# Half-tile pipelining of the first six layernorm tiles, with a reordered load and warm-up schedule in the opening phase

A Trainium2 kernel in raw Bass for eight cores, reviewed for correctness before it was run.

## The reference

~~~python
import numpy as np
import jax
import jax.numpy as jnp
def _softmax(x, axis=-1):
    return jax.nn.softmax(x, axis=axis)
def _gelu(x):
    return jax.nn.gelu(x, approximate=True)
def _silu(x):
    return jax.nn.silu(x)
def _sigmoid(x):
    return jax.nn.sigmoid(x)
def _layernorm(x, axis=-1, eps=1e-5):
    m = jnp.mean(x, axis=axis, keepdims=True)
    v = jnp.var(x, axis=axis, keepdims=True)
    return (x - m) / jnp.sqrt(v + eps)
def _scatter_add(tgt, idx, src, axis=0):
    return tgt.at[idx].add(src)
def _segment_sum(src, seg, n):
    return jax.ops.segment_sum(src, seg, n)
kernel_name = 'mk_seq_preln_d1_jaxref_1024_ff8b7b'
def setup_inputs(seed: int = 0):
    np.random.seed(seed)
    _w = jnp.asarray
    def _L0_attn_setup():
        import jax, jax.numpy as jnp
        import numpy as np
        D = 1024
        key = jax.random.key(seed)
        k0, k1, k2, k3 = jax.random.split(key, 4)
        x = jax.random.normal(k0, (4, 2048, D), dtype=jnp.float32)
        Wk = jax.random.normal(k1, (D, D), dtype=jnp.float32) * 0.02
        Wq = jax.random.normal(k2, (D, D), dtype=jnp.float32) * 0.02
        Wv = jax.random.normal(k3, (D, D), dtype=jnp.float32) * 0.02
        return {'x': x, 'Wk': Wk, 'Wq': Wq, 'Wv': Wv}
    _L0_attn_in = _L0_attn_setup()
    def _L0_ffn_setup():
        import jax, jax.numpy as jnp
        import numpy as np
        B, S, IN, OUT = (4, 8192, 1024, 1024)
        EPS = 1e-06
        def _xla_quantized_matmul(x2d, weight_q, weight_scale):
            amax = jnp.max(jnp.abs(x2d), axis=-1, keepdims=True)
            x_scale = jnp.maximum(amax, EPS) / 127.0
            x_q = jnp.clip(jnp.round(x2d / x_scale), -128, 127).astype(jnp.int8)
            acc = jax.lax.dot_general(x_q, weight_q, (((1,), (1,)), ((), ())), preferred_element_type=jnp.int32)
            return acc.astype(jnp.float32) * x_scale * weight_scale[None, :]
        key = jax.random.key(seed)
        k1, k2, k3, k4 = jax.random.split(key, 4)
        x = jax.random.normal(k1, (B, S, IN), dtype=jnp.float32)
        weight_q = jax.random.randint(k2, (OUT, IN), -128, 128, dtype=jnp.int32).astype(jnp.int8)
        weight_scale = jax.random.uniform(k3, (OUT,), dtype=jnp.float32, minval=0.001, maxval=0.01)
        bias = jax.random.normal(k4, (OUT,), dtype=jnp.float32) * 0.01
        return {'x': x, 'weight_q': weight_q, 'weight_scale': weight_scale, 'bias': bias}
    _L0_ffn_in = _L0_ffn_setup()
    _d = {
        "L0_attn_x": _L0_attn_in["x"],
        "L0_attn_Wk": _L0_attn_in["Wk"],
        "L0_attn_Wq": _L0_attn_in["Wq"],
        "L0_attn_Wv": _L0_attn_in["Wv"],
        "L0_ffn_weight_q": _L0_ffn_in["weight_q"],
        "L0_ffn_weight_scale": _L0_ffn_in["weight_scale"],
        "L0_ffn_bias": _L0_ffn_in["bias"],
    }
    _x0 = _d["L0_attn_x"]
    _d["L0_attn_x"] = jax.random.normal(jax.random.fold_in(jax.random.key(seed), 1), (8, 2048, 1024), dtype=_x0.dtype)
    del _x0
    return _d
def reference(L0_attn_x, L0_attn_Wk, L0_attn_Wq, L0_attn_Wv, L0_ffn_weight_q, L0_ffn_weight_scale, L0_ffn_bias):
    def _L0_attn_ref(x, Wk, Wq, Wv):
        import jax, jax.numpy as jnp
        import numpy as np
        D = 1024
        K = x @ Wk
        Q = x @ Wq
        V = x @ Wv
        N = Q.shape[-2]
        d = K.shape[-1]
        scores = jnp.einsum('bnd,bmd->bnm', Q, K) / jnp.sqrt(jnp.float32(d))
        causal = jnp.tril(jnp.ones((N, N), dtype=bool))
        scores = jnp.where(causal[None, :, :], scores, -jnp.inf)
        attn = jax.nn.softmax(scores, axis=-1)
        return attn @ V
    def _L0_ffn_ref(x, weight_q, weight_scale, bias):
        import jax, jax.numpy as jnp
        import numpy as np
        B, S, IN, OUT = (4, 8192, 1024, 1024)
        EPS = 1e-06
        def _xla_quantized_matmul(x2d, weight_q, weight_scale):
            amax = jnp.max(jnp.abs(x2d), axis=-1, keepdims=True)
            x_scale = jnp.maximum(amax, EPS) / 127.0
            x_q = jnp.clip(jnp.round(x2d / x_scale), -128, 127).astype(jnp.int8)
            acc = jax.lax.dot_general(x_q, weight_q, (((1,), (1,)), ((), ())), preferred_element_type=jnp.int32)
            return acc.astype(jnp.float32) * x_scale * weight_scale[None, :]
        orig_shape = x.shape
        x2d = x.reshape(-1, orig_shape[-1])
        out = _xla_quantized_matmul(x2d, weight_q, weight_scale)
        out = out.reshape(*orig_shape[:-1], out.shape[-1])
        out = out + bias
        return out
    x = L0_attn_x
    x = x + _L0_attn_ref(_layernorm(x, axis=-1), L0_attn_Wk, L0_attn_Wq, L0_attn_Wv)
    x = x + _L0_ffn_ref(_layernorm(x, axis=-1), L0_ffn_weight_q, L0_ffn_weight_scale, L0_ffn_bias)
    return x
~~~

## The kernel before

This version passed the check below.

~~~python
import numpy as np
import ml_dtypes
from contextlib import ExitStack
import concourse.bass as bass
import concourse.mybir as mybir
from concourse.bass_utils import run_bass_kernel_spmd
F32 = mybir.dt.float32
BF16 = mybir.dt.bfloat16
I8 = mybir.dt.int8
AF = mybir.ActivationFunctionType
ALU = mybir.AluOpType
AX = mybir.AxisListType
S, D = 2048, 1024
NT = S // 128
KC = D // 128
C_RND = 12582912.0
NEG_MASK = -1.0e30
LN_EPS = 1e-5
Q_EPS = 1e-6
NQB = 6
NV = 2 * NT
NM = 2 * KC
NQ = 2 * KC
NF = 2 * KC
FPT = 4
NX = 6
NT0 = 4
NTA = 6
ORDER = [t for z in range(NT // 2) for t in (NT - 1 - z, z)]
LAGA = 2
LAG = 4
LATE = NT - LAG - 1
NTP = NT - 2
SEMS = (
    "d_ident", "d_wqt", "d_mask", "d_wsb", "d_bb",
    "d_wv0", "d_wv1", "d_wv2", "d_wv3", "d_wv4", "d_wv5", "d_wv6", "d_wv7", "d_wq0", "d_wq1", "d_wq2", "d_wq3",
    "d_wk0", "d_wk1", "d_wk2", "d_wk3",
    "d_x0", "d_x1", "d_x2", "d_x3", "d_x4", "d_x5",
    "d_xr0", "d_xr1", "d_y0", "d_y1", "d_AT0", "d_AT1", "d_xqT0", "d_xqT1",
    "s_eps", "s_bn", "s_stat", "s_ln", "s_rstd", "s_xn",
    "s_trx", "s_xnT0", "s_xnT", "s_grp", "s_evV", "s_evW", "s_evF0", "s_evF",
    "s_sc", "s_max", "s_bias", "s_exp", "s_lsum", "s_linv",
    "s_av", "s_x1", "s_x1b",
    "s_bn2", "s_stat2", "s_negm2", "s_ln2", "s_rstd2", "s_nmr2", "s_xn1",
    "s_amax", "s_xsc", "s_inv", "s_xqf", "s_rnd", "s_trq", "s_xqT", "s_xqTl",
    "s_ffn", "s_t2", "s_out", "s_outl", "s_cst",
)
def build_nc():
    nc = bass.Bass("TRN2", target_bir_lowering=False,
                   dynamic_dma_scratch_size=8192)
    x_h = nc.dram_tensor("x", [S, D], F32, kind="ExternalInput").ap()
    wqT_h = nc.dram_tensor("wqT", [D, D], F32, kind="ExternalInput").ap()
    wkT_h = nc.dram_tensor("wkT", [D, D], F32, kind="ExternalInput").ap()
    wv_h = nc.dram_tensor("wv", [D, D], F32, kind="ExternalInput").ap()
    wqt_h = nc.dram_tensor("wqt", [D, D], I8, kind="ExternalInput").ap()
    wsb_h = nc.dram_tensor("wsb", [128, D], F32, kind="ExternalInput").ap()
    bb_h = nc.dram_tensor("bb", [128, D], F32, kind="ExternalInput").ap()
    mask_h = nc.dram_tensor("mask", [128, 128], BF16, kind="ExternalInput").ap()
    ident_h = nc.dram_tensor("ident", [128, 128], BF16, kind="ExternalInput").ap()
    y_h = nc.dram_tensor("y", [S, D], F32, kind="ExternalOutput").ap()
    off = [(nc.sbuf_base + 31) & ~31]
    def at(name, shape, dtype):
        nbytes = int(np.prod(shape[1:])) * mybir.dt.size(dtype)
        nbytes = (nbytes + 31) & ~31
        h = nc.alloc_sbuf_tensor_at(name, shape, dtype, offset=off[0])
        off[0] += nbytes
        return h
    ident = at("ident_sb", [128, 128], BF16)
    mask = at("mask_sb", [128, 128], BF16)
    st1 = [at(f"st1_{i}", [128, 32], F32) for i in range(4)]
    eps = at("eps", [128, 8], F32)
    st3 = [at(f"st3_{i}", [128, 32], F32) for i in range(6)]
    wsb = at("wsb_sb", [128, D], F32)
    bb = at("bb_sb", [128, D], F32)
    xr = [at(f"xr{i}", [128, D], F32) for i in range(2)]
    xnT = at("xnT", [128, KC * S], BF16)
    Vt = at("Vt", [128, NT * D], BF16)
    R = off[0]
    wqTs = at("wqT_sb", [128, KC * D], BF16)
    wkTs = at("wkT_sb", [128, KC * D], BF16)
    off[0] = R
    QT = at("QT", [128, KC * S], BF16)
    R = off[0]
    wvs = at("wv_sb", [128, KC * D], BF16)
    off[0] = R
    wqt = at("wqt_sb", [128, KC * D], BF16)
    Wm = at("Wm", [128, KC * D], BF16)
    R = off[0]
    xbuf = [at(f"xbuf{i}", [128, D], F32) for i in range(NX)]
    xnbuf = [at(f"xnbuf{i}", [128, D], BF16) for i in range(3)]
    p12_top = off[0]
    off[0] = R
    A_sb = [at(f"A_sb{i}", [128, S], BF16) for i in range(2)]
    AT_sb = [at(f"AT_sb{i}", [128, NT, 128], BF16) for i in range(2)]
    x1 = [at(f"x1_{i}", [128, D], F32) for i in range(2)]
    x1b = [at(f"x1b{i}", [128, D], F32) for i in range(4)]
    xn1 = at("xn1", [128, D], F32)
    xqf = at("xqf", [128, D], F32)
    xq = [at(f"xq{i}", [128, D], BF16) for i in range(2)]
    xqT = [at(f"xqT{i}", [128, KC, 128], BF16) for i in range(2)]
    t2 = at("t2", [128, D], F32)
    outf = [at(f"outf{i}", [128, D], F32) for i in range(2)]
    top = max(off[0], p12_top)
    assert top <= nc.sbuf_top, f"SBUF overflow: {top} > {nc.sbuf_top}"
    nc.sbuf_base = top
    psBF = nc.alloc_psum_tensor("psBF", [128, 2048], BF16)
    psF1 = nc.alloc_psum_tensor("psF1", [128, 1024], F32)
    psF2 = nc.alloc_psum_tensor("psF2", [128, 1024], F32)
    psF3 = nc.alloc_psum_tensor("psF3", [128, 1024], F32)
    def psT(par):
        return psBF[:, par * 1024:(par + 1) * 1024]
    def psQ(b):
        t_ = (psF1, psF2, psF3)[b // 2]
        return t_[:, (b % 2) * 512:(b % 2 + 1) * 512]
    psS = (psF1, psF2)
    psMM = psF3
    psFF = psBF[:].bitcast(F32)
    psTQ = [psMM[:].bitcast(BF16)[:, 0:1024], psMM[:].bitcast(BF16)[:, 1024:2048]]
    def psFFN(j, sl):
        t_ = {LATE + 1: psF2[:], LATE + 2: psF1[:], NT - 1: psMM[:]}.get(j, psFF)
        return t_[:, sl * 512:(sl + 1) * 512]
    def xn1_of(h):
        return xn1[:] if h < NT - 1 else A_sb[0][:].bitcast(F32)
    def xqf_of(h):
        return xqf[:] if h < NT - 1 else A_sb[1][:].bitcast(F32)
    def x1b_of(h):
        return x1b[h % 4] if h < NT - 1 else xr[(NT - 2) % 2]
    def t2_of(j):
        if j in (LATE + 1, NT - 1):
            return AT_sb[1][:].rearrange("p c r -> p (c r)").bitcast(F32)
        return xn1[:] if j == LATE + 2 else t2[:]
    def xqT_of(j):
        return AT_sb[0][:, 0:KC, :] if j == NTP - 1 else xqT[j % 2][:]
    groups = [("v", t, sl) for sl in range(2) for t in range(NT0)]
    groups += [("v", t, sl) for t in range(NT0, NT) for sl in range(2)]
    groups += [("m", ac, sl) for sl in range(2) for ac in range(KC)]
    groups += [("q", c, b4) for b4 in (3, 0, 2, 1) for c in range(KC)]
    def grp_dst(kind, c, b4):
        if kind == "v":
            return Vt[:, c * D + b4 * 512: c * D + (b4 + 1) * 512]
        if kind == "m":
            return Wm[:, c * D + b4 * 512: c * D + (b4 + 1) * 512]
        return QT[:, c * S + b4 * 512: c * S + (b4 + 1) * 512]
    def grp_ops(kind, c, b4, kc):
        if kind == "v":
            return (xnT[:, kc * S + c * 128: kc * S + (c + 1) * 128],
                    wvs[:, (b4 * KC + kc) * 512: (b4 * KC + kc + 1) * 512])
        if kind == "m":
            return (wqTs[:, kc * D + c * 128: kc * D + (c + 1) * 128],
                    wkTs[:, kc * D + b4 * 512: kc * D + (b4 + 1) * 512])
        return (Wm[:, kc * D + c * 128: kc * D + (c + 1) * 128],
                xnT[:, kc * S + b4 * 512: kc * S + (b4 + 1) * 512])
    def halves(i):
        nch = ORDER[i] + 1
        return [(lo, min(lo + 8, nch)) for lo in range(0, nch, 8)]
    def nhalf(i):
        return sum(len(halves(n)) for n in range(i + 1))
    def half_left(i, k):
        for n in range(i - 1, -1, -1):
            if len(halves(n)) > k:
                return nhalf(n - 1) + k + 1
        return 0
    def wide(i):
        return sum(len(halves(n)) == 2 for n in range(i + 1))
    with ExitStack() as ctx:
        e = ctx.enter_context
        sem = {s: e(nc.semaphore(s)) for s in SEMS}
        def wait(eng, name, n):
            if n > 0:
                eng.wait_ge(sem[name], n)
        def wait_x(eng, t):
            eng.wait_ge(sem[f"d_x{t % NX}"], 16 * (t // NX + 1))
        def sync_program(sy):
            sy.dma_start(ident[:], ident_h).then_inc(sem["d_ident"], 16)
            for t in range(NT):
                if t in (4, 5):
                    sy.wait_ge(sem[f"d_wv{(4, 6)[t - 4]}"], 16)
                if t >= NX:
                    sy.wait_ge(sem["s_xn"], t - NX + 1)
                sy.dma_start(xbuf[t % NX][:], x_h[t * 128:(t + 1) * 128, :]).then_inc(
                    sem[f"d_x{t % NX}"], 16)
            sy.wait_ge(sem["d_wk3"], 16)
            sy.dma_start(mask[:], mask_h).then_inc(sem["d_mask"], 16)
            sy.dma_start(wsb[:], wsb_h).then_inc(sem["d_wsb"], 16)
            sy.dma_start(bb[:], bb_h).then_inc(sem["d_bb"], 16)
            for it in range(NT + LAG + 1):
                i, r, m, j = it, it - 1, it - LAGA - 1, it - LAG - 1
                if 0 <= r < NT:
                    tr = ORDER[r]
                    if r >= 2:
                        sy.wait_ge(sem["s_x1"], 2 * (r - 1))
                    sy.dma_start(xr[r % 2][:], x_h[tr * 128:(tr + 1) * 128, :]).then_inc(
                        sem[f"d_xr{r % 2}"], 16)
                if 0 <= m < NTP:
                    sy.wait_ge(sem["s_rnd"], m + 1)
                    if m == NTP - 1:
                        sy.wait_ge(sem["s_av"], 2 * (NT - 1))
                    elif m >= 2:
                        sy.wait_ge(sem["s_ffn"], 2 * (m - 1))
                    sy.dma_start_transpose(xqT_of(m), xq[m % 2][:]).then_inc(
                        sem[f"d_xqT{m % 2}"], 16)
                if 0 <= j < NT - 1:
                    tj = ORDER[j]
                    sy.wait_ge(sem["s_out"], j + 1)
                    sy.dma_start(y_h[tj * 128:(tj + 1) * 128, :], outf[j % 2][:]).then_inc(
                        sem[f"d_y{j % 2}"], 16)
                if i < NT:
                    nch = ORDER[i] + 1
                    sy.wait_ge(sem["s_exp"], nhalf(i))
                    if i >= 2:
                        sy.wait_ge(sem["s_av"], 2 * (i - 1))
                    sy.dma_start_transpose(AT_sb[i % 2][:, 0:nch, :],
                                           A_sb[i % 2][:, 0:nch * 128]).then_inc(
                        sem[f"d_AT{i % 2}"], 16)
            tj = ORDER[NT - 1]
            for sl in range(2):
                cols = slice(sl * 512, (sl + 1) * 512)
                sy.wait_ge(sem["s_outl"], sl + 1)
                sy.dma_start(y_h[tj * 128:(tj + 1) * 128, cols],
                             t2_of(NT - 1)[:, cols]).then_inc(sem[f"d_y{(NT - 1) % 2}"], 16)
            sy.wait_ge(sem["d_y0"], 16 * (NT // 2))
            sy.wait_ge(sem["d_y1"], 16 * (NT // 2 + 1))
        def gpsimd_program(g):
            def load_pair(w_sb, w_dram, p, name):
                g.dma_start(
                    w_sb[:, 2 * p * D:(2 * p + 2) * D].rearrange("p (c d) -> p c d", d=D),
                    w_dram[p * 256:(p + 1) * 256, :].rearrange("(c p) d -> p c d", p=128)
                ).then_inc(sem[name], 16)
            for p in range(8):
                g.dma_start(wvs[:, p * D:(p + 1) * D],
                            wv_h[p * 128:(p + 1) * 128, :]).then_inc(sem[f"d_wv{p}"], 16)
            wait_x(g, NT0 + 1)
            for p in range(4):
                load_pair(wqTs, wqT_h, p, f"d_wq{p}")
                load_pair(wkTs, wkT_h, p, f"d_wk{p}")
            g.wait_ge(sem["s_grp"], NV)
            g.dma_start(wqt[:].rearrange("p (c d) -> p c d", d=D),
                        wqt_h.rearrange("(c p) d -> p c d", p=128)).then_inc(sem["d_wqt"], 16)
            g.wait_ge(sem["d_bb"], 16)
            def add_bias(h):
                g.wait_ge(sem["s_x1"], 2 * (h + 1))
                if 4 <= h < NT - 1:
                    g.wait_ge(sem["s_out"], h - 3)
                g.tensor_add(x1b_of(h)[:], x1[h % 2][:], bb[:]).then_inc(sem["s_x1b"], 1)
            def add_out(j):
                g.wait_ge(sem["s_t2"], 2 * (j + 1))
                g.wait_ge(sem["s_x1b"], j + 1)
                if j >= 2:
                    g.wait_ge(sem[f"d_y{j % 2}"], 16 * (j // 2))
                g.tensor_add(outf[j % 2][:], t2_of(j), x1b_of(j)[:]).then_inc(sem["s_out"], 1)
            for i in range(LAGA, NT):
                add_bias(i - LAGA)
                if 0 <= i - LAG < LATE:
                    add_out(i - LAG)
            add_bias(NT - 2)
            add_bias(NT - 1)
            for j in range(LATE, NT - 1):
                add_out(j)
        def tensor_program(te):
            def transposes(t):
                te.wait_ge(sem["s_xn"], t + 1)
                wait(te, "s_xnT0", min(t - 1, NTA))
                wait(te, "s_xnT", t - 1 - NTA)
                for c in range(KC):
                    ins = te.transpose(psT(t % 2)[:, c * 128:(c + 1) * 128],
                                       xnbuf[t % 3][:, c * 128:(c + 1) * 128], ident[:])
                ins.then_inc(sem["s_trx"], 1)
            def bank_free(g):
                if g >= NQB:
                    if g - NQB < NV:
                        te.wait_ge(sem["s_evV"], g - NQB + 1)
                    else:
                        te.wait_ge(sem["s_evW"], g - NQB - NV + 1)
            def group(g):
                bank_free(g)
                for kc in range(KC):
                    lhsT, rhs = grp_ops(*groups[g], kc)
                    ins = te.matmul(psQ(g % NQB), lhsT, rhs, start=(kc == 0),
                                    stop=(kc == KC - 1))
                ins.then_inc(sem["s_grp"], 1)
            def six_groups(g0, names):
                for kc in range(KC):
                    if kc % 2 == 0:
                        for name in names:
                            te.wait_ge(sem[f"{name}{kc // 2}"], 16)
                    for g in range(g0, g0 + NQB):
                        if kc == 0:
                            bank_free(g)
                        lhsT, rhs = grp_ops(*groups[g], kc)
                        ins = te.matmul(psQ(g % NQB), lhsT, rhs, start=(kc == 0),
                                        stop=(kc == KC - 1))
                        if kc == KC - 1:
                            ins.then_inc(sem["s_grp"], 1)
            def idle_turns(n):
                for _ in range(n):
                    te.matmul(psQ(NQB - 1)[:, 0:128], ident[:], ident[:], start=True, stop=True)
            def first_values(sl, q, tiles):
                te.wait_ge(sem[f"d_wv{sl * 4 + q}"], 16)
                for t in tiles:
                    te.wait_ge(sem["s_xnT0"], t + 1)
                    g = sl * NT0 + t
                    if q == 0:
                        bank_free(g)
                    for kc in (2 * q, 2 * q + 1):
                        lhsT, rhs = grp_ops("v", t, sl, kc)
                        ins = te.matmul(psQ(g % NQB), lhsT, rhs, start=(kc == 0),
                                        stop=(kc == KC - 1))
                    if q == 3:
                        ins.then_inc(sem["s_grp"], 1)
            te.wait_ge(sem["d_ident"], 16)
            idle_turns(75)
            transposes(0)
            idle_turns(16)
            first_values(0, 0, (0,))
            idle_turns(18)
            first_values(0, 1, (0,))
            transposes(1)
            idle_turns(15)
            first_values(0, 0, (1,))
            first_values(0, 1, (1,))
            idle_turns(8)
            transposes(2)
            first_values(0, 2, (0, 1))
            first_values(0, 3, (0, 1))
            for q in range(4):
                first_values(0, q, (2,))
            transposes(3)
            first_values(1, 0, (0, 1, 2))
            first_values(1, 1, (0, 1, 2))
            for q in range(4):
                first_values(0, q, (3,))
            first_values(1, 0, (3,))
            first_values(1, 1, (3,))
            first_values(1, 2, (0, 1, 2, 3))
            first_values(1, 3, (0, 1))
            transposes(4)
            first_values(1, 3, (2, 3))
            for t in range(NT0, NT):
                if t < NTA:
                    te.wait_ge(sem["s_xnT0"], t + 1)
                else:
                    te.wait_ge(sem["s_xnT"], t + 1 - NTA)
                group(2 * t)
                if t + 1 < NT:
                    transposes(t + 1)
                group(2 * t + 1)
            six_groups(NV, ["d_wq", "d_wk"])
            for g in range(NV + NQB, NV + NM):
                group(g)
            te.wait_ge(sem["s_evW"], NM // 2)
            for g in range(NV + NM, NV + NM + NQ):
                if g == NV + NM + KC // 2:
                    te.wait_ge(sem["s_evW"], NM)
                group(g)
            def late_queries(f):
                if 2 <= f < FPT + 2:
                    te.wait_ge(sem["s_evF0"], f - 1)
                elif f >= 2:
                    te.wait_ge(sem["s_evF"], f - 1 - FPT)
                for kc in range(KC):
                    lhsT, rhs = grp_ops(*groups[NV + NM + NQ + f], kc)
                    ins = te.matmul(psFF[:, (f % 2) * 512:(f % 2 + 1) * 512], lhsT, rhs,
                                    start=(kc == 0), stop=(kc == KC - 1))
                ins.then_inc(sem["s_grp"], 1)
            def scores(i):
                ti = ORDER[i]
                for k, (lo, hi) in enumerate(halves(i)):
                    if i == 0:
                        te.wait_ge(sem["s_evW"], NM + NQ - 2 + 2 * k)
                    wait(te, "s_exp", half_left(i, k))
                    nb = (hi - lo) * 128
                    for kc in range(KC):
                        for b in range(0, nb, 512):
                            n = min(512, nb - b)
                            masked = lo + (b + n) // 128 == ti + 1
                            c0 = kc * S + lo * 128 + b
                            ins = te.matmul(psS[k][:, b:b + n],
                                            QT[:, kc * S + ti * 128: kc * S + (ti + 1) * 128],
                                            xnT[:, c0:c0 + n], start=(kc == 0),
                                            stop=(kc == KC - 1 and not masked))
                    if hi == ti + 1:
                        ins = te.matmul(psS[k][:, nb - 128:nb], ident[:], mask[:],
                                        start=False, stop=True)
                    ins.then_inc(sem["s_sc"], 1)
            def attend(h):
                nch = ORDER[h] + 1
                te.wait_ge(sem[f"d_AT{h % 2}"], 16 * (h // 2 + 1))
                for sl in range(2):
                    wait(te, "s_x1", 2 * (h - 1) + sl + 1)
                    for jj in range(nch):
                        ins = te.matmul(psMM[:, sl * 512:(sl + 1) * 512],
                                        AT_sb[h % 2][:, jj, :],
                                        Vt[:, jj * D + sl * 512: jj * D + (sl + 1) * 512],
                                        start=(jj == 0), stop=(jj == nch - 1))
                    ins.then_inc(sem["s_av"], 1)
            def feed_forward(j, sl, kcs=range(KC)):
                if kcs[0] == 0:
                    if j < NTP:
                        te.wait_ge(sem[f"d_xqT{j % 2}"], 16 * (j // 2 + 1))
                    else:
                        te.wait_ge(sem["s_xqT" if j == NTP else "s_xqTl"], 1)
                    if j <= LATE:
                        wait(te, "s_t2", 2 * (j - 1) + sl + 1)
                    elif j == NTP:
                        te.wait_ge(sem["s_t2"], 2 * LATE + sl + 1)
                    elif j < NTP:
                        te.wait_ge(sem["s_exp"], nhalf(NT - 1))
                for kc in kcs:
                    ins = te.matmul(psFFN(j, sl), xqT_of(j)[:, kc, :],
                                    wqt[:, kc * D + sl * 512: kc * D + (sl + 1) * 512],
                                    start=(kc == 0), stop=(kc == KC - 1))
                if kcs[-1] == KC - 1:
                    ins.then_inc(sem["s_ffn"], 1)
            def transpose_q(j):
                te.wait_ge(sem["s_x1"], 2 * NT)
                te.wait_ge(sem["s_rnd"], j + 1)
                for c in range(KC):
                    ins = te.transpose(psTQ[j - NTP][:, c * 128:(c + 1) * 128],
                                       xq[j % 2][:, c * 128:(c + 1) * 128], ident[:])
                ins.then_inc(sem["s_trq"], 1)
            te.wait_ge(sem["d_mask"], 16)
            te.wait_ge(sem["d_wqt"], 16)
            for i in range(NT):
                h, j = i - LAGA, i - LAG
                scores(i)
                if h >= 0:
                    attend(h)
                for f in range(i * FPT, min((i + 1) * FPT, NF)):
                    late_queries(f)
                if j == 0:
                    te.wait_ge(sem["s_evF"], NF - FPT)
                if 0 <= j < LATE:
                    feed_forward(j, 0)
                    feed_forward(j, 1)
            feed_forward(LATE, 0)
            attend(NT - 2)
            attend(NT - 1)
            feed_forward(LATE, 1)
            feed_forward(NTP - 2, 0)
            feed_forward(NTP - 2, 1)
            feed_forward(NTP - 1, 0)
            feed_forward(NTP - 1, 1, range(0, KC // 2))
            transpose_q(NT - 2)
            feed_forward(NTP - 1, 1, range(KC // 2, KC))
            feed_forward(NT - 2, 0)
            transpose_q(NT - 1)
            feed_forward(NT - 2, 1)
            feed_forward(NT - 1, 0)
            feed_forward(NT - 1, 1)
        def vector_program(v):
            v.memset(eps[:, 0:1], LN_EPS).then_inc(sem["s_eps"], 1)
            v.memset(eps[:, 2:3], C_RND).then_inc(sem["s_cst"], 1)
            v.memset(eps[:, 3:4], -C_RND).then_inc(sem["s_cst"], 1)
            def stats(t):
                stt = st1[t % 4]
                wait_x(v, t)
                for k in range(2):
                    v.bn_stats(stt[:, 6 * k:6 * k + 6],
                               xbuf[t % NX][:, k * 512:(k + 1) * 512]).then_inc(sem["s_bn"], 1)
                v.wait_ge(sem["s_bn"], 2 * t + 2)
                v.bn_aggr(stt[:, 12:14], stt[:, 0:12]).then_inc(sem["s_stat"], 1)
            def normalize(t):
                stt = st1[t % 4]
                v.wait_ge(sem["s_rstd"], t + 1)
                wait(v, "s_trx", t - 2)
                v.tensor_scalar(xnbuf[t % 3][:], xbuf[t % NX][:], stt[:, 12:13], stt[:, 17:18],
                                ALU.subtract, ALU.mult).then_inc(sem["s_xn"], 1)
            def copy_out(t):
                v.wait_ge(sem["s_trx"], t + 1)
                v.tensor_copy(
                    xnT[:].rearrange("p (c s) -> p c s", s=S)[:, :, t * 128:(t + 1) * 128],
                    psBF[:].rearrange("p (q c u) -> p q c u", q=2, u=128)[:, t % 2]
                ).then_inc(sem["s_xnT"], 1)
            for t in range(NT):
                stats(t)
                if t > NTA:
                    copy_out(t - 1)
                normalize(t)
            copy_out(NT - 1)
            for n, (kind, c, b4) in enumerate(groups[NV:NV + NM + NQ]):
                v.wait_ge(sem["s_grp"], NV + n + 1)
                v.tensor_copy(grp_dst(kind, c, b4), psQ((NV + n) % NQB)).then_inc(sem["s_evW"], 1)
            def row_max(i):
                stt = st3[i % 6]
                hv = halves(i)
                for k, (lo, hi) in enumerate(hv):
                    v.wait_ge(sem["s_sc"], nhalf(i - 1) + k + 1)
                    v.reduce_max(stt[:, k:k + 1], psS[k][:, 0:(hi - lo) * 128],
                                 axis=AX.X).then_inc(sem["s_max"], 1)
                v.wait_ge(sem["s_max"], nhalf(i))
                if len(hv) == 2:
                    v.tensor_scalar(stt[:, 2:3], stt[:, 0:1], stt[:, 1:2], -1.0 / 32.0,
                                    ALU.max, ALU.mult).then_inc(sem["s_bias"], 1)
                else:
                    v.tensor_scalar(stt[:, 2:3], stt[:, 0:1], -1.0 / 32.0, None,
                                    ALU.mult).then_inc(sem["s_bias"], 1)
            def row_sum(i):
                stt = st3[i % 6]
                v.wait_ge(sem["s_exp"], nhalf(i))
                if len(halves(i)) == 2:
                    v.tensor_scalar(stt[:, 4:5], stt[:, 4:5], stt[:, 5:6], None,
                                    ALU.add).then_inc(sem["s_lsum"], 1)
                    v.wait_ge(sem["s_lsum"], wide(i))
                v.reciprocal(stt[:, 6:7], stt[:, 4:5]).then_inc(sem["s_linv"], 1)
            def round_rows(m):
                v.wait_ge(sem["s_xqf"], m + 1)
                if m >= 2:
                    v.wait_ge(sem[f"d_xqT{m % 2}"], 16 * (m // 2))
                v.tensor_scalar(xq[m % 2][:], xqf_of(m), C_RND, C_RND,
                                ALU.add, ALU.subtract).then_inc(sem["s_rnd"], 1)
            def residual(h, sls=(0, 1)):
                hst = st3[h % 6]
                v.wait_ge(sem[f"d_xr{h % 2}"], 16 * (h // 2 + 1))
                v.wait_ge(sem["s_linv"], h + 1)
                wait(v, "s_x1b", h - 1)
                wait(v, "s_xn1", h - 1)
                for sl in sls:
                    cols = slice(sl * 512, (sl + 1) * 512)
                    v.wait_ge(sem["s_av"], 2 * h + sl + 1)
                    v.scalar_tensor_tensor(x1[h % 2][:, cols], psMM[:, cols], hst[:, 6:7],
                                           xr[h % 2][:, cols], ALU.mult,
                                           ALU.add).then_inc(sem["s_x1"], 1)
            def residual_stats(h):
                hst = st3[h % 6]
                for sl in range(2):
                    v.wait_ge(sem["s_x1"], 2 * h + sl + 1)
                    v.bn_stats(hst[:, 8 + 6 * sl:14 + 6 * sl],
                               x1[h % 2][:, sl * 512:(sl + 1) * 512]).then_inc(sem["s_bn2"], 1)
                v.wait_ge(sem["s_bn2"], 2 * h + 2)
                v.bn_aggr(hst[:, 20:22], hst[:, 8:20]).then_inc(sem["s_stat2"], 1)
                v.wait_ge(sem["s_stat2"], h + 1)
                v.tensor_scalar(hst[:, 22:23], hst[:, 20:21], -1.0, None,
                                ALU.mult).then_inc(sem["s_negm2"], 1)
            def scale_out(j, sl):
                cols = slice(sl * 512, (sl + 1) * 512)
                v.wait_ge(sem["d_wsb"], 16)
                if j <= LATE:
                    wait(v, "s_out", j)
                elif j == LATE + 1:
                    v.wait_ge(sem["s_av"], 2 * NT)
                elif j == LATE + 2:
                    v.wait_ge(sem["s_xqf"], NT - 1)
                else:
                    v.wait_ge(sem["s_out"], j - 2)
                v.wait_ge(sem["s_ffn"], 2 * j + sl + 1)
                v.scalar_tensor_tensor(t2_of(j)[:, cols], psFFN(j, sl), st3[j % 6][:, 27:28],
                                       wsb[:, cols], ALU.mult,
                                       ALU.mult).then_inc(sem["s_t2"], 1)
            def abs_max(h):
                v.wait_ge(sem["s_xn1"], h + 1)
                v.reduce_max(st3[h % 6][:, 26:27], xn1_of(h), axis=AX.X,
                             apply_absolute_value=True).then_inc(sem["s_amax"], 1)
            def scales(h):
                hst = st3[h % 6]
                v.wait_ge(sem["s_amax"], h + 1)
                v.tensor_scalar(hst[:, 27:28], hst[:, 26:27], Q_EPS, 1.0 / 127.0,
                                ALU.max, ALU.mult).then_inc(sem["s_xsc"], 1)
                v.wait_ge(sem["s_xsc"], h + 1)
                v.reciprocal(hst[:, 28:29], hst[:, 27:28]).then_inc(sem["s_inv"], 1)
            def quant_scale(h):
                abs_max(h)
                scales(h)
            def add_last(sl):
                j = NT - 1
                cols = slice(sl * 512, (sl + 1) * 512)
                v.wait_ge(sem["s_t2"], 2 * j + sl + 1)
                v.wait_ge(sem["s_x1b"], j + 1)
                v.tensor_add(t2_of(j)[:, cols], t2_of(j)[:, cols],
                             x1b_of(j)[:, cols]).then_inc(sem["s_outl"], 1)
            def copy_queries(f):
                v.wait_ge(sem["s_grp"], NV + NM + NQ + f + 1)
                v.tensor_copy(grp_dst(*groups[NV + NM + NQ + f]),
                              psFF[:, (f % 2) * 512:(f % 2 + 1) * 512]).then_inc(sem["s_evF0"], 1)
            for i in range(NT):
                h, m, j = i - LAGA, i - LAGA - 1, i - LAG
                row_max(i)
                if i == 0:
                    for f in range(FPT):
                        copy_queries(f)
                if m >= 0:
                    round_rows(m)
                if h >= 0:
                    residual(h)
                    residual_stats(h)
                row_sum(i)
                if 0 <= j < LATE:
                    scale_out(j, 0)
                    scale_out(j, 1)
                if 0 <= h < NT - LAGA - 1:
                    quant_scale(h)
            scale_out(LATE, 0)
            residual(NT - 2, (0,))
            abs_max(NT - 3)
            residual(NT - 2, (1,))
            scales(NT - 3)
            residual_stats(NT - 2)
            residual(NT - 1)
            residual_stats(NT - 1)
            quant_scale(NT - 2)
            scale_out(LATE, 1)
            quant_scale(NT - 1)
            scale_out(LATE + 1, 0)
            v.wait_ge(sem["s_trq"], 1)
            v.wait_ge(sem["s_ffn"], 2 * (NT - 3))
            v.tensor_copy(xqT_of(NT - 2).rearrange("p c r -> p (c r)"),
                          psTQ[0]).then_inc(sem["s_xqT"], 1)
            scale_out(LATE + 1, 1)
            for j in (LATE + 2, NT - 2, NT - 1):
                scale_out(j, 0)
                scale_out(j, 1)
            add_last(0)
            add_last(1)
        def scalar_program(s):
            s.wait_ge(sem["s_eps"], 1)
            s.activation(eps[:, 1:2], eps[:, 0:1], AF.Exp)
            def rstd(t):
                stt = st1[t % 4]
                s.wait_ge(sem["s_stat"], t + 1)
                s.activation(stt[:, 16:17], stt[:, 13:14], AF.Ln,
                             bias=eps[:, 0:1]).then_inc(sem["s_ln"], 1)
                s.wait_ge(sem["s_ln"], t + 1)
                s.activation(stt[:, 17:18], stt[:, 16:17], AF.Exp,
                             scale=-0.5).then_inc(sem["s_rstd"], 1)
            def copy_values(gs):
                for g in gs:
                    s.wait_ge(sem["s_grp"], g + 1)
                    s.copy(grp_dst(*groups[g]), psQ(g % NQB)).then_inc(sem["s_evV"], 1)
            def copy_out(t):
                s.wait_ge(sem["s_trx"], t + 1)
                s.copy(xnT[:].rearrange("p (c s) -> p c s", s=S)[:, :, t * 128:(t + 1) * 128],
                       psBF[:].rearrange("p (q c u) -> p q c u", q=2, u=128)[:, t % 2]
                       ).then_inc(sem["s_xnT0"], 1)
            for t in range(NT0):
                rstd(t)
                if t < NT0 - 1:
                    copy_out(t)
            copy_values((0, 1))
            copy_out(NT0 - 1)
            copy_values((2, 3))
            rstd(NT0)
            copy_values((4, 5))
            copy_out(NT0)
            rstd(NT0 + 1)
            copy_values((6, 7))
            copy_out(NT0 + 1)
            rstd(NT0 + 2)
            for t in range(NT0, NT):
                copy_values((2 * t, 2 * t + 1))
                if t + 3 < NT:
                    rstd(t + 3)
            def scale_rows(m):
                s.wait_ge(sem["s_inv"], m + 1)
                wait(s, "s_rnd", m)
                s.activation(xqf_of(m), xn1_of(m), AF.Identity,
                             scale=st3[m % 6][:, 28:29]).then_inc(sem["s_xqf"], 1)
            def scale_round(m):
                s.wait_ge(sem["s_inv"], m + 1)
                s.wait_ge(sem["s_cst"], 2)
                s.wait_ge(sem["s_rnd"], m)
                if m == NT - 1:
                    s.wait_ge(sem["d_AT1"], 16 * (NT // 2))
                s.activation(xqf_of(m), xn1_of(m), AF.Identity, scale=st3[m % 6][:, 28:29],
                             bias=eps[:, 2:3]).then_inc(sem["s_xqf"], 1)
                s.wait_ge(sem["s_xqf"], m + 1)
                s.wait_ge(sem[f"d_xqT{m % 2}"], 16 * (min(m, NTP) // 2))
                s.activation(xq[m % 2][:], xqf_of(m), AF.Identity,
                             bias=eps[:, 3:4]).then_inc(sem["s_rnd"], 1)
            def exps(i):
                stt = st3[i % 6]
                s.wait_ge(sem["s_bias"], i + 1)
                if i >= 2:
                    s.wait_ge(sem[f"d_AT{i % 2}"], 16 * (i // 2))
                for k, (lo, hi) in enumerate(halves(i)):
                    s.activation(A_sb[i % 2][:, lo * 128:hi * 128], psS[k][:, 0:(hi - lo) * 128],
                                 AF.Exp, scale=1.0 / 32.0, bias=stt[:, 2:3],
                                 accum_out=stt[:, 4 + k:5 + k]).then_inc(sem["s_exp"], 1)
            def normalize2(h):
                hst = st3[h % 6]
                s.wait_ge(sem["s_stat2"], h + 1)
                s.activation(hst[:, 23:24], hst[:, 21:22], AF.Ln,
                             bias=eps[:, 0:1]).then_inc(sem["s_ln2"], 1)
                s.wait_ge(sem["s_ln2"], h + 1)
                s.activation(hst[:, 24:25], hst[:, 23:24], AF.Exp,
                             scale=-0.5).then_inc(sem["s_rstd2"], 1)
                s.wait_ge(sem["s_rstd2"], h + 1)
                s.wait_ge(sem["s_negm2"], h + 1)
                s.activation(hst[:, 25:26], hst[:, 22:23], AF.Identity,
                             scale=hst[:, 24:25]).then_inc(sem["s_nmr2"], 1)
                s.wait_ge(sem["s_nmr2"], h + 1)
                if h < NT - 1:
                    wait(s, "s_xqf", h)
                else:
                    s.wait_ge(sem["d_AT0"], 16 * (NT // 2))
                s.activation(xn1_of(h), x1[h % 2][:], AF.Identity, scale=hst[:, 24:25],
                             bias=hst[:, 25:26]).then_inc(sem["s_xn1"], 1)
            def copy_queries(f):
                s.wait_ge(sem["s_grp"], NV + NM + NQ + f + 1)
                s.copy(grp_dst(*groups[NV + NM + NQ + f]),
                       psFF[:, (f % 2) * 512:(f % 2 + 1) * 512]).then_inc(sem["s_evF"], 1)
            for i in range(NT):
                h, m = i - LAGA, i - LAGA - 1
                if m >= 0:
                    scale_rows(m)
                exps(i)
                late = range(i * FPT, min((i + 1) * FPT, NF)) if i > 0 else ()
                for f in late[:FPT // 2]:
                    copy_queries(f)
                if h >= 0:
                    normalize2(h)
                for f in late[FPT // 2:]:
                    copy_queries(f)
            scale_round(NT - 3)
            normalize2(NT - 2)
            normalize2(NT - 1)
            scale_round(NT - 2)
            scale_round(NT - 1)
            s.wait_ge(sem["s_trq"], 2)
            s.wait_ge(sem["s_ffn"], 2 * (LATE + 1))
            s.copy(xqT_of(NT - 1).rearrange("p c r -> p (c r)"),
                   psTQ[1]).then_inc(sem["s_xqTl"], 1)
        block = e(nc.Block())
        block.sync(sync_program)
        block.gpsimd(gpsimd_program)
        block.tensor(tensor_program)
        block.vector(vector_program)
        block.scalar(scalar_program)
    return nc
_NC_CACHE = None
def _get_nc():
    global _NC_CACHE
    if _NC_CACHE is None:
        _NC_CACHE = build_nc()
    return _NC_CACHE
def kernel(L0_attn_x, L0_attn_Wk, L0_attn_Wq, L0_attn_Wv,
           L0_ffn_weight_q, L0_ffn_weight_scale, L0_ffn_bias):
    x = np.ascontiguousarray(np.asarray(L0_attn_x, dtype=np.float32))
    wkT = np.ascontiguousarray(np.asarray(L0_attn_Wk, dtype=np.float32).T)
    wqT = np.ascontiguousarray(np.asarray(L0_attn_Wq, dtype=np.float32).T)
    wv = np.ascontiguousarray(np.asarray(L0_attn_Wv, dtype=np.float32).reshape(
        4, 2, 128, 2, 512).transpose(3, 0, 2, 1, 4).reshape(D, D))
    wqt = np.ascontiguousarray(np.asarray(L0_ffn_weight_q).T)
    wsb = np.ascontiguousarray(np.broadcast_to(
        np.asarray(L0_ffn_weight_scale, dtype=np.float32)[None, :], (128, D)))
    bb = np.ascontiguousarray(np.broadcast_to(
        np.asarray(L0_ffn_bias, dtype=np.float32)[None, :], (128, D)))
    r = np.arange(128)
    mask = np.where(r[:, None] >= r[None, :], 0.0, NEG_MASK).astype(ml_dtypes.bfloat16)
    ident = np.eye(128).astype(ml_dtypes.bfloat16)
    nc = _get_nc()
    in_maps = [dict(x=x[b], wqT=wqT, wkT=wkT, wv=wv, wqt=wqt,
                    wsb=wsb, bb=bb, mask=mask, ident=ident) for b in range(8)]
    res = run_bass_kernel_spmd(nc, in_maps, core_ids=list(range(8)))
    out = np.stack([np.asarray(res.results[b]["y"]) for b in range(8)], axis=0)
    return out.astype(np.float32)
~~~

## The change

The change shortens the opening of the kernel by handling each of the first NTA = 6 input tiles in two halves: normalize, transpose and copy-out each signal per 512 columns, so the first value projections can start after half a tile. Each half gets its own PSUM bank of psBF, and `pieces(n)` translates tile counts into the new semaphore counts. The x tile 0 load now goes ahead of the identity and of the value weights. The warm-up matmuls, the early value groups and the ScalarE and VectorE order are rearranged to match.

~~~diff
--- before.py
+++ after.py
@@ -167,19 +167,22 @@
         sem = {s: e(nc.semaphore(s)) for s in SEMS}
         def wait(eng, name, n):
             if n > 0:
                 eng.wait_ge(sem[name], n)
+        def pieces(n):
+            return n + min(n, NTA)
         def wait_x(eng, t):
             eng.wait_ge(sem[f"d_x{t % NX}"], 16 * (t // NX + 1))
         def sync_program(sy):
-            sy.dma_start(ident[:], ident_h).then_inc(sem["d_ident"], 16)
             for t in range(NT):
-                if t in (4, 5):
-                    sy.wait_ge(sem[f"d_wv{(4, 6)[t - 4]}"], 16)
+                if NT0 <= t < NT0 + 3:
+                    sy.wait_ge(sem[f"d_wv{(1, 4, 6)[t - NT0]}"], 16)
                 if t >= NX:
-                    sy.wait_ge(sem["s_xn"], t - NX + 1)
+                    sy.wait_ge(sem["s_xn"], pieces(t - NX + 1))
                 sy.dma_start(xbuf[t % NX][:], x_h[t * 128:(t + 1) * 128, :]).then_inc(
                     sem[f"d_x{t % NX}"], 16)
+                if t == 0:
+                    sy.dma_start(ident[:], ident_h).then_inc(sem["d_ident"], 16)
             sy.wait_ge(sem["d_wk3"], 16)
             sy.dma_start(mask[:], mask_h).then_inc(sem["d_mask"], 16)
             sy.dma_start(wsb[:], wsb_h).then_inc(sem["d_wsb"], 16)
             sy.dma_start(bb[:], bb_h).then_inc(sem["d_bb"], 16)
@@ -225,8 +228,9 @@
                 g.dma_start(
                     w_sb[:, 2 * p * D:(2 * p + 2) * D].rearrange("p (c d) -> p c d", d=D),
                     w_dram[p * 256:(p + 1) * 256, :].rearrange("(c p) d -> p c d", p=128)
                 ).then_inc(sem[name], 16)
+            wait_x(g, 0)
             for p in range(8):
                 g.dma_start(wvs[:, p * D:(p + 1) * D],
                             wv_h[p * 128:(p + 1) * 128, :]).then_inc(sem[f"d_wv{p}"], 16)
             wait_x(g, NT0 + 1)
@@ -257,10 +261,19 @@
             for j in range(LATE, NT - 1):
                 add_out(j)
         def tensor_program(te):
             def transposes(t):
-                te.wait_ge(sem["s_xn"], t + 1)
-                wait(te, "s_xnT0", min(t - 1, NTA))
+                if t < NTA:
+                    for hf in range(2):
+                        te.wait_ge(sem["s_xn"], 2 * t + hf + 1)
+                        wait(te, "s_xnT0", 2 * (t - 1) + hf + 1 if t > 0 else 0)
+                        for c in range(hf * KC // 2, (hf + 1) * KC // 2):
+                            ins = te.transpose(psT(hf)[:, c * 128:(c + 1) * 128],
+                                               xnbuf[t % 3][:, c * 128:(c + 1) * 128], ident[:])
+                        ins.then_inc(sem["s_trx"], 1)
+                    return
+                te.wait_ge(sem["s_xn"], pieces(t + 1))
+                te.wait_ge(sem["s_xnT0"], 2 * NTA)
                 wait(te, "s_xnT", t - 1 - NTA)
                 for c in range(KC):
                     ins = te.transpose(psT(t % 2)[:, c * 128:(c + 1) * 128],
                                        xnbuf[t % 3][:, c * 128:(c + 1) * 128], ident[:])
@@ -296,9 +309,9 @@
                     te.matmul(psQ(NQB - 1)[:, 0:128], ident[:], ident[:], start=True, stop=True)
             def first_values(sl, q, tiles):
                 te.wait_ge(sem[f"d_wv{sl * 4 + q}"], 16)
                 for t in tiles:
-                    te.wait_ge(sem["s_xnT0"], t + 1)
+                    te.wait_ge(sem["s_xnT0"], 2 * t + q // 2 + 1)
                     g = sl * NT0 + t
                     if q == 0:
                         bank_free(g)
                     for kc in (2 * q, 2 * q + 1):
@@ -307,38 +320,33 @@
                                         stop=(kc == KC - 1))
                     if q == 3:
                         ins.then_inc(sem["s_grp"], 1)
             te.wait_ge(sem["d_ident"], 16)
-            idle_turns(75)
+            idle_turns(72)
             transposes(0)
-            idle_turns(16)
+            idle_turns(40)
             first_values(0, 0, (0,))
-            idle_turns(18)
-            first_values(0, 1, (0,))
             transposes(1)
-            idle_turns(15)
+            idle_turns(6)
             first_values(0, 0, (1,))
-            first_values(0, 1, (1,))
-            idle_turns(8)
+            first_values(0, 1, (0, 1))
             transposes(2)
-            first_values(0, 2, (0, 1))
-            first_values(0, 3, (0, 1))
-            for q in range(4):
-                first_values(0, q, (2,))
+            first_values(0, 0, (2,))
+            first_values(0, 1, (2,))
+            idle_turns(6)
             transposes(3)
-            first_values(1, 0, (0, 1, 2))
-            first_values(1, 1, (0, 1, 2))
-            for q in range(4):
+            first_values(0, 2, (0, 1, 2))
+            for q in range(3):
                 first_values(0, q, (3,))
-            first_values(1, 0, (3,))
-            first_values(1, 1, (3,))
+            first_values(0, 3, (0, 1, 2, 3))
+            first_values(1, 0, (0, 1, 2, 3))
+            first_values(1, 1, (0, 1, 2, 3))
+            transposes(4)
             first_values(1, 2, (0, 1, 2, 3))
-            first_values(1, 3, (0, 1))
-            transposes(4)
-            first_values(1, 3, (2, 3))
+            first_values(1, 3, (0, 1, 2, 3))
             for t in range(NT0, NT):
                 if t < NTA:
-                    te.wait_ge(sem["s_xnT0"], t + 1)
+                    te.wait_ge(sem["s_xnT0"], 2 * (t + 1))
                 else:
                     te.wait_ge(sem["s_xnT"], t + 1 - NTA)
                 group(2 * t)
                 if t + 1 < NT:
@@ -461,18 +469,27 @@
                 v.bn_aggr(stt[:, 12:14], stt[:, 0:12]).then_inc(sem["s_stat"], 1)
             def normalize(t):
                 stt = st1[t % 4]
                 v.wait_ge(sem["s_rstd"], t + 1)
-                wait(v, "s_trx", t - 2)
-                v.tensor_scalar(xnbuf[t % 3][:], xbuf[t % NX][:], stt[:, 12:13], stt[:, 17:18],
-                                ALU.subtract, ALU.mult).then_inc(sem["s_xn"], 1)
+                wait(v, "s_trx", pieces(t - 2) if t > 2 else 0)
+                n = 2 if t < NTA else 1
+                for hf in range(n):
+                    cols = slice(hf * D // n, (hf + 1) * D // n)
+                    v.tensor_scalar(xnbuf[t % 3][:, cols], xbuf[t % NX][:, cols], stt[:, 12:13],
+                                    stt[:, 17:18], ALU.subtract, ALU.mult).then_inc(sem["s_xn"], 1)
             def copy_out(t):
-                v.wait_ge(sem["s_trx"], t + 1)
+                v.wait_ge(sem["s_trx"], pieces(t + 1))
                 v.tensor_copy(
                     xnT[:].rearrange("p (c s) -> p c s", s=S)[:, :, t * 128:(t + 1) * 128],
                     psBF[:].rearrange("p (q c u) -> p q c u", q=2, u=128)[:, t % 2]
                 ).then_inc(sem["s_xnT"], 1)
-            for t in range(NT):
+            stats(0)
+            normalize(0)
+            stats(1)
+            stats(2)
+            normalize(1)
+            normalize(2)
+            for t in range(3, NT):
                 stats(t)
                 if t > NTA:
                     copy_out(t - 1)
                 normalize(t)
@@ -625,25 +642,30 @@
                 for g in gs:
                     s.wait_ge(sem["s_grp"], g + 1)
                     s.copy(grp_dst(*groups[g]), psQ(g % NQB)).then_inc(sem["s_evV"], 1)
             def copy_out(t):
-                s.wait_ge(sem["s_trx"], t + 1)
-                s.copy(xnT[:].rearrange("p (c s) -> p c s", s=S)[:, :, t * 128:(t + 1) * 128],
-                       psBF[:].rearrange("p (q c u) -> p q c u", q=2, u=128)[:, t % 2]
-                       ).then_inc(sem["s_xnT0"], 1)
-            for t in range(NT0):
-                rstd(t)
-                if t < NT0 - 1:
-                    copy_out(t)
+                for hf in range(2):
+                    cs = slice(hf * KC // 2, (hf + 1) * KC // 2)
+                    s.wait_ge(sem["s_trx"], 2 * t + hf + 1)
+                    s.copy(xnT[:].rearrange("p (c s) -> p c s", s=S)[:, cs,
+                                                                     t * 128:(t + 1) * 128],
+                           psBF[:].rearrange("p (q c u) -> p q c u", q=2, u=128)[:, hf, cs]
+                           ).then_inc(sem["s_xnT0"], 1)
+            rstd(0)
+            copy_out(0)
+            rstd(1)
+            rstd(2)
+            copy_out(1)
+            copy_out(2)
+            rstd(3)
+            copy_out(3)
             copy_values((0, 1))
-            copy_out(NT0 - 1)
+            rstd(4)
             copy_values((2, 3))
-            rstd(NT0)
-            copy_values((4, 5))
-            copy_out(NT0)
-            rstd(NT0 + 1)
-            copy_values((6, 7))
-            copy_out(NT0 + 1)
+            copy_out(4)
+            copy_values((4, 5, 6, 7))
+            rstd(5)
+            copy_out(5)
             rstd(NT0 + 2)
             for t in range(NT0, NT):
                 copy_values((2 * t, 2 * t + 1))
                 if t + 3 < NT:
~~~

## The check

The check is the build for the chip, then a run in the instruction-level simulator with its race detector on. The run must end, and the outputs must be finite and agree with the reference within bounds. The ways it can end:

A. it passes
B. a data race: two accesses to the same memory (SBUF, PSUM or DRAM) that nothing orders, a PSUM bank conflict among them
C. a semaphore race: a wait that different increments can meet, or an increment or clear that is not ordered with a wait and can change what the wait sees
D. deadlock or hang: instructions wait on each other for ever, whether the build finds the cycle, the simulator stops, or the run times out
E. NaN or inf turns up in an output or on the way
F. wrong values: finite, but they differ from the reference by more than the check allows
G. a read of memory that was never written or still holds another tile's data, or an access out of bounds
H. the build refuses the kernel: no space, an operand or instruction that the hardware rules do not allow, or a check of the builder such as low-precision accumulation
I. the chip stops the program with an error

## The review, before the run

**Semaphore counts.** `normalize` now adds 2 to s_xn for t < 6 and 1 after that, so n finished tiles give n + min(n, 6), which is `pieces(n)`.
- The reload of xbuf waits `pieces(t - NX + 1)`: x6 waits 2, x12 waits 13, x15 waits 16. Each value covers normalize(t-6) whole.
- s_trx follows the same rule. normalize(3) waits 2 and normalize(9) waits 13, so both halves of transposes(t-3) have left `xnbuf[t % 3]`.
- VectorE's copy_out(6) waits 13, which is transposes(6).
- s_xnT0 ends at 12, and `te.wait_ge(sem["s_xnT0"], 2 * NTA)` matches it.
- Each of these semaphores has one incrementing engine, so an intermediate value names one instruction.

**psBF banks.** Half hf of an early tile writes `psT(hf)` columns c*128 for c in 0..3 or 4..7, and ScalarE reads `[:, hf, cs]`, the same bank and chunks. Before overwriting, PE waits s_xnT0 >= 2(t-1)+hf+1, the copy of the same half of the previous tile. PE and ScalarE are therefore never on one bank together. Unwritten halves of the banks are not read.

**Hand-over at tile 6.** This place deserves the least trust. transposes(6) fills bank 0 and transposes(7) bank 1, both after s_xnT0 >= 12, so every ScalarE read is over. transposes(8) waits s_xnT >= 1, which is copy_out(6). VectorE reads whole banks only from tile 6 on, when all eight chunks are written.

**Value groups.** Groups 0 to 3 each get q = 0, 1, 2, 3 in order, and so do groups 4 to 7. Completions run g = 0..3 in `first_values(0, 3, ...)` and then 4..7, as `copy_values` expects from s_grp. q = 0, 1 use kc 0..3 and wait for 2t+1; q = 2, 3 wait for 2t+2. Groups 6 and 7 reuse banks 0 and 1 after s_evV >= 1 and 2. Open groups lie in different banks. `idle_turns` writes bank 5, and the last call comes before group 5 starts.

**Deadlock.** ScalarE runs rstd 0, copy 0, rstd 1, rstd 2, copy 1, copy 2, rstd 3, copy 3, values 0-1.
- rstd(2) needs stats(2), which VectorE now issues before normalize(1).
- copy_out(2) needs transposes(2), which needs normalize(2) and d_wv1. copy_out(3) needs normalize(3), whose rstd precedes it.
- values 0-1 need `first_values(0, 3, ...)`, which needs copy_out(3) and d_wv3. rstd(4) follows; normalize(4) then feeds transposes(4).
- PE reaches transposes(4) after groups 6 and 7 obtain s_evV 1 and 2, already given. Values 4-7 need no later tile.
- copy_out(5) needs transposes(5), behind group(8), which needs s_evV >= 3; values 2-3 came earlier.
- Sync waits d_wv1, d_wv4, d_wv6 for x4, x5, x6. GpSimd issues all eight loads after x0 alone, before its wait on x5.

**st1 reuse.** stats(4) overwrites st1[0] after normalize(0), which waited for rstd(0). rstd(4) writes columns 16 and 17 after copy_out(0), itself downstream of normalize(0). The new VectorE order holds only st1[0..2] before stats(3).

**d_x0.** GpSimd's new wait for 16 cannot meet a stray increment: x6 is issued after d_wv6, which GpSimd starts after that wait.

**Shapes and numerics.** Slices are 512 columns or four chunks and match on both sides. The arithmetic per element is unchanged, and the start and stop flags still fall on kc 0 and 7. Space and instruction kinds are as before.

A 93%, B 2%, C 1%, D 2%, E 0.3%, F 0.9%, G 0.3%, H 0.3%, I 0.2%

Forecast: A

## The result

The version passed the check. It also gave the right result on a Trainium2 chip.

## An earlier try

An earlier version of this change failed with a data race:

~~~text
PsumBankConflict: PSUM bank conflict (core 0): Activation READ(psBF) and the earlier PE WRITE(psBF) both use PSUM bank 0, partitions 0-31, and nothing orders them: the earlier instruction is PE instruction #80 and engine Activation is only synchronized with PE instructions through #76. Two engines may not access one 2048-byte PSUM bank within the same 32-partition quadrant at the same time, reads included and whether or not their bytes overlap (here partitions 0-127 on PE and 0-127 on Activation): the bank is one single-ported RAM per partition and the hardware does not arbitrate. On trn2 the NEFF runs to completion and NRT reports TRAINIUM_NC_ERROR_TYPE_PSUM_COLLISION (NRT_EXEC_COMPLETED_WITH_ERR, code 1004), a colliding read can return corrupted data and a colliding Activation or DVE write is mostly dropped; measured for every pairing of a PE write, an Activation read or write and a DVE read or write in one block, clean across quadrants and across banks. Order the two with a semaphore wait, or put them on different banks. (neuron-cc's scheduler fences such pairs, in a pass concourse does not run; Tile serializes the accesses to each PSUM bank.)
[cut]
~~~

From that version to this one:

~~~diff
--- before.py
+++ after.py
@@ -262,15 +262,22 @@
                 add_out(j)
         def tensor_program(te):
             def transposes(t):
-                wait(te, "s_xnT0", 2 * min(t - 1, NTA))
+                if t < NTA:
+                    for hf in range(2):
+                        te.wait_ge(sem["s_xn"], 2 * t + hf + 1)
+                        wait(te, "s_xnT0", 2 * (t - 1) + hf + 1 if t > 0 else 0)
+                        for c in range(hf * KC // 2, (hf + 1) * KC // 2):
+                            ins = te.transpose(psT(hf)[:, c * 128:(c + 1) * 128],
+                                               xnbuf[t % 3][:, c * 128:(c + 1) * 128], ident[:])
+                        ins.then_inc(sem["s_trx"], 1)
+                    return
+                te.wait_ge(sem["s_xn"], pieces(t + 1))
+                te.wait_ge(sem["s_xnT0"], 2 * NTA)
                 wait(te, "s_xnT", t - 1 - NTA)
-                n = 2 if t < NTA else 1
-                for hf in range(n):
-                    te.wait_ge(sem["s_xn"], pieces(t) + hf + 1)
-                    for c in range(hf * KC // n, (hf + 1) * KC // n):
-                        ins = te.transpose(psT(t % 2)[:, c * 128:(c + 1) * 128],
-                                           xnbuf[t % 3][:, c * 128:(c + 1) * 128], ident[:])
-                    ins.then_inc(sem["s_trx"], 1)
+                for c in range(KC):
+                    ins = te.transpose(psT(t % 2)[:, c * 128:(c + 1) * 128],
+                                       xnbuf[t % 3][:, c * 128:(c + 1) * 128], ident[:])
+                ins.then_inc(sem["s_trx"], 1)
             def bank_free(g):
                 if g >= NQB:
                     if g - NQB < NV:
@@ -641,7 +648,7 @@
                     s.wait_ge(sem["s_trx"], 2 * t + hf + 1)
                     s.copy(xnT[:].rearrange("p (c s) -> p c s", s=S)[:, cs,
                                                                      t * 128:(t + 1) * 128],
-                           psBF[:].rearrange("p (q c u) -> p q c u", q=2, u=128)[:, t % 2, cs]
+                           psBF[:].rearrange("p (q c u) -> p q c u", q=2, u=128)[:, hf, cs]
                            ).then_inc(sem["s_xnT0"], 1)
             rstd(0)
             copy_out(0)
~~~

## Which parts matter

Each of these was run through the same check:

- the change without its part at lines 174 to 229 (from `sy.dma_start(ident[:], ident_h).then_inc(sem["d_ident"], 16)`) of the kernel before: failed with a data race ("RaceCondition: Single-core race (core 0) / WRITE(xbuf0_68) without proper synchronization with prior op READ(xbuf0_68) which is DVE instruction #8, but this WRITE is only synchronized with DVE instructions through #7. The current op is SDMA packets on HWDGE queue of SP (qSPDynamicHW) engines 0,1,2,3,4,5,6,7,8,9,10,11,12,13,14,15 (#7 on engine 0). / Prior Instruction I-2521 : DVE TensorScalarPtr out=[dt.bfloat16@xnbuf0_74_set+512:[[1024, 128], [1, 512]]] in=[dt.float32@xbuf0_68_set+512:[[1024, 128], [1, 512]], dt.float32@st1_0_45_set+12:[[32, 128], [1, 1]")
- the change without its part at lines 261 to 262 (from `te.wait_ge(sem["s_xn"], t + 1)`) of the kernel before: failed with a data race ("RaceCondition: Single-core race (core 0) / READ(xnbuf0_74) without proper synchronization with prior op WRITE(xnbuf0_74) which is DVE instruction #8, but this READ is only synchronized with DVE instructions through #7. / Prior Instruction I-2511 : DVE TensorScalarPtr out=[dt.bfloat16@xnbuf0_74_set+512:[[1024, 128], [1, 512]]] in=[dt.float32@xbuf0_68_set+512:[[1024, 128], [1, 512]], dt.float32@st1_0_45_set+12:[[32, 128], [1, 1]], dt.float32@st1_0_45_set+17:[[32, 128], [1, 1]]] op0=AluOpType.subtract reverse0=False op1=AluOpType.mult reverse1=False apply_t")
- the change without its part at lines 465 to 469 (from `wait(v, "s_trx", t - 2)`) of the kernel before: deadlocked ("DeadlockException: Deadlock detected! / simulate(): machine quiescent with 5 timeline(s) still parked — deadlock: /   core 0 I-109: parked on SemWait { wait: SyncWait { sync_type: semaphore, id: 140, ant_name: Some("s_xn"), wait_mode: sem_ge_imm, wait_value: Some(2), wait_reg: None }, receive_overhead_ns: 0 }")

## Why

Three places carry the risk: who owns a bank of psBF, what each semaphore count means, and the engine order of the first tiles.

**Banks of psBF.** One bank holds 1024 bf16 columns, so `psT(0)` and `psT(1)` are separate banks.
- For tiles 0 to 5 each half has its own bank. PE writes `psT(hf)` and ScalarE reads `[:, hf, cs]`. ScalarE first waits for `2 * t + hf + 1` on s_trx.
- Before refilling bank hf, PE waits until s_xnT0 reaches `2 * (t - 1) + hf + 1`, which is the copy of that half of the tile before.

The earlier try chose the bank with `t % 2`, so both halves of a tile shared one bank. ScalarE could start after the first half's increment, while nothing kept PE from writing the second half there.

The conflict message fits a count of PE's matmuls and transposes. The 72 idle turns come first, so the first half of tile 0 ends at 76 and the second half ends at 80. ScalarE was ordered only through 76. The two halves use different columns, and that does not help. The PSUM page of the Trainium skill says that accesses to disjoint columns of one bank collide as well.

**The hand-over at tile 6.** Here banks go by tile parity again and VectorE takes over the copies. `te.wait_ge(sem["s_xnT0"], 2 * NTA)` waits for all twelve half copies before PE writes either bank whole. From tile 8 on, s_xnT orders the reuse. No run changes this wait alone: not run.

**Counts.** `normalize` now adds two to s_xn for each of the first six tiles. `pieces(n)` turns a tile count into the new value, for example 2 for one tile and 13 for seven.
- *Part at lines 174 to 229 left out.* The first reload of xbuf0, tile 6, waits for s_xn of 1. VectorE runs three memsets, three instructions of `stats(0)`, then the halves of `normalize(0)` as 7 and 8. The load was ordered only through 7, and the tool reported a race on xbuf0.
- *Part at lines 261 to 262 left out.* The transposes of tile 0 start after one increment and read all of xnbuf0. The tool reported a read ordered through 7 against the write of 8.
- *Part at lines 465 to 469 left out.* `normalize` signals once per tile, and the run deadlocked.

**That deadlock, in code order.**
- PE stands at the second half of `transposes(0)`, which waits for s_xn of 2. The signal it would give comes after that wait.
- VectorE has passed `normalize(0)`, which now gives only 1. `normalize(1)` would give the second increment and stands behind its wait for s_rstd of 2.
- On ScalarE, `rstd(1)` stands after `copy_out(0)`, whose second half waits for s_trx of 2.

So PE waits for VectorE, VectorE for ScalarE, and ScalarE for PE. The tool line prints one wait for s_xn of 2. Both this PE wait and the load of tile 6 have that value, and the line does not name the engine.

**Value groups.** `2 * t + q // 2 + 1` asks for one half when q is 0 or 1 (chunks 0 to 3) and for both when q is 2 or 3. Waiting one lower for q = 2 would let PE read chunks 4 and 5 of tile 3 in xnT before their copy; for tiles 0 to 2 the waits in `transposes(3)` already cover those copies. Not run.

**Not settled.** The run without lines 174 to 229 reverts several edits of the loads together, and only the s_xn wait shows as the cause. The new ScalarE and VectorE order, the `pieces` wait on s_trx in `normalize` and the idle counts have no run of their own.

## On a chip

The result states that this version also gave the right result on a Trainium2 chip, so correct output there is not left open for the run that was made. A simulator pass does not show whether the opening became shorter. The TensorE page of the Trainium skill says that the moment the array's clock speeds up varies from run to run, and no timing is shown.

## The review in hindsight

The forecast of A was right. The step that decided it is in the bank paragraph: half hf writes `psT(hf)`, ScalarE reads `[:, hf, cs]`, and PE waits for "the copy of the same half of the previous tile". That is exactly the point at which the earlier try failed, and the review settled it by bank rather than by columns.

The count paragraph also held. It worked out that x6 waits for 2. The run with the loads' part left out shows why 1 would not do. The deadlock paragraph walked ScalarE's order against PE and VectorE with real values.

The place named as least trusted, the hand-over at tile 6, was closed with `s_xnT0 >= 12`. That reasoning agrees with the code, though no run tests that wait by itself.

## What to carry to other kernels

When work on one PSUM tile is split so that a reader starts after the first part, check that the writer cannot be on the reader's bank within the same 32-partition quadrant while the reader runs, through separate banks or quadrants, or a wait of the writer for the reader. With separate banks, check as well that each refill waits for the copy out of that bank. Different columns of one bank are not enough. When a producer begins to signal more often, recompute every wait on that semaphore. A wait left at the old count ordered an overwrite or a read after only half a tile, which the tool reported as a race, and keeping the old producer with new waits deadlocked.
